# A change to a kernel

A Trainium2 kernel in Tile. Each change is traced through the code before it is run; then its result is given, and at the end why.

## The kernel

This version passes the check below. Parts that the changes do not touch are left out, as marked.

~~~python
import math
from contextlib import ExitStack
import numpy as np
import concourse.bass as bass
import concourse.tile as tile
from concourse import mybir
from concourse._compat import with_exitstack
from concourse.masks import make_identity
F32 = mybir.dt.float32
BF16 = mybir.dt.bfloat16
I32 = mybir.dt.int32
U32 = mybir.dt.uint32
# ... lines 13 to 17 left out
P = 128
B, S, D = 8, 256, 256
NT = B * S // P
H, HD = 16, 16
HP = 32
CTX = 512
XH, XD = 16, 64
E = 8
TOP = S // E
# ... lines 27 to 56 left out
def beyond(ctx: ExitStack, tc: tile.TileContext, out: bass.AP, pos_i, exp_i, xs, packs, yo, stored):
    nc = tc.nc
    one = ctx.enter_context(tc.tile_pool(name="o1", bufs=1))
    work = ctx.enter_context(tc.tile_pool(name="o2", bufs=2))
    mm = ctx.enter_context(tc.tile_pool(name="omm", bufs=2, space=PSUM))
    ident = one.tile([P, P], F32, name="ident")
    make_identity(nc, ident)
    full, tail = FF // P, FF % P
    for t in range(COMMON, TILES):
        xr = work.tile([P, D], F32, tag="xr", name="xr")
        nc.sync.dma_start(xr, xs[bass.ts(t, P), :])
        ps = mm.tile([P, 2, P], F32, tag="tr", name="tr")
        for c in range(2):
            nc.tensor.transpose(ps[:, c, :], xr[:, bass.ts(c, P)], ident)
        xrT = work.tile([P, 2, P], F32, tag="xrT", name="xrT")
        nc.scalar.copy(xrT, ps)
# ... lines 73 to 75 left out
        for g in range(2):
# ... lines 77 to 94 left out
            for i in range(NFC):
                nc.tensor.matmul(
                    y[half], mid[:, i, half], w2[:, i, :], start=i == 0, stop=i == NFC - 1, skip_group_check=True
                )
        yr = work.tile([P, D], F32, tag="yr", name="yr")
        nc.scalar.copy(yr, y)
# ... lines 101 to 124 left out
):
    nc = tc.nc
    const = ctx.enter_context(tc.tile_pool(name="const", bufs=1))
# ... lines 128 to 146 left out
    bs = wa.tile([P, 3, D], F32, name="bias")
# ... lines 148 to 161 left out
    ident = const.tile([P, P], F32, name="ident")
    make_identity(nc, ident)
# ... lines 164 to 170 left out
    nc.vector.tensor_reduce(
        mask4, ident.rearrange("p (g m d) -> p m g d", g=2, m=4), AX.XY, ALU.add
    )
    dens = const.tile([P, 3, NT, H], F32, name="dens")
# ... lines 175 to 199 left out
    def layernorm_T(b, work, mm):
# ... lines 201 to 203 left out
            last = normed(xn[:, t, :], x[:, 2 * b + t, :], mv, rs, t)
        return last, transposed(xn, work, mm, "xnT")
    def product(out, lhsT, rhs, start, stop):
        for h in (slice(0, 64), slice(64, P)):
            nc.tensor.matmul(out[h], lhsT[:, h], rhs, start=start, stop=stop, skip_group_check=True)
    def transposed(rows, work, mm, tag, dst=None):
        ps = mm.tile([P, 2, 2 * P], F32, tag="mm", name="tr")
        for t in range(2):
            for c in range(2):
                nc.tensor.transpose(ps[:, c, t * P : (t + 1) * P], rows[:, t, c * P : (c + 1) * P], ident)
        if dst is None:
            dst = work.tile([P, 2, 2 * P], F32, tag=tag, name=tag)
# ... lines 216 to 231 stand in the diff
            if m % 2:
                nc.scalar.activation(qm[:, m], ps, AF.Copy, scale=masks[:, m : m + 1])
# ... lines 234 to 240 stand in the diff
            for kt in range(2):
                q0 = P if causal and kt else 0
                n = S - q0
                st = scp.tile([P, 2, 2, S], F32, tag="sc", name="st")
                for i in range(2):
                    for g in range(2):
                        rows = slice(64 * g, 64 * g + 64)
                        nc.tensor.matmul(
                            st[:, g, i, :n],
                            kT[rows, c, bass.ts(kt, P)],
                            qm[rows, 2 * mq + i, c, q0:],
                            start=True,
                            stop=True,
                        )
                pT = work.tile([P, 2, 2, S], F32, tag="pT", name="pT", bufs=4)
                kb = {} if bias is None else {"bias": bias[:, kt : kt + 1]}
                nc.scalar.activation(pT[:, :, :, :n], st[:, :, :, :n], AF.Exp, scale=scale, **kb)
                if causal:
                    nc.gpsimd.affine_select(
                        out=pT[:, :, :, :P],
                        in_=pT[:, :, :, :P],
                        compare_op=ALU.is_ge,
                        fill=0.0,
                        base=0,
                        pattern=[[0, 2], [0, 2], [1, P]],
                        channel_multiplier=-1,
# ... lines 267 to 317 stand in the diff
            qc,
            qk.rearrange("p (h d) -> p h d", d=HD),
            cos[:, t, :].unsqueeze(1).to_broadcast([P, 2 * H, HD]),
            ALU.mult,
        )
        qs = work.tile([P, 2 * H, HD], F32, tag="qs", name="qs")
        if layer == 0:
            of = "p (h i s) -> p s h i"
            src, dst = qk.rearrange(of, s=2, i=HD // 2), qs.rearrange("p h (i s) -> p s h i", s=2)
            sn = sin0[:, t, :].rearrange("p (i s) -> p s i", s=2)
        else:
            of = "p (h s i) -> p s h i"
            src, dst = qk.rearrange(of, s=2, i=HD // 2), qs.rearrange("p h (s i) -> p s h i", s=2)
            sn = sin1[:, t, :].rearrange("p (s i) -> p s i", s=2)
        for s in range(2):
            nc.vector.tensor_tensor(
                dst[:, s],
                src[:, 1 - s],
                sn[:, s, :].unsqueeze(1).to_broadcast([P, 2 * H, HD // 2]),
                ALU.mult,
# ... lines 338 to 344 stand in the diff
            if self.layer == 0 and self.b > 1:
                load_x(self.b)
            if self.layer == 1:
                pack(self.b)
        def prepare(self):
            self.head, xnT = layernorm_T(self.b, work, mm)
            yield
            qkr = work.tile([P, 2, 2 * D], F32, tag="qkr", name="qkr")
            for t in range(2):
                cols = bass.ts(t, P)
                def projected(ps, lo, hi):
                    for c in range(2):
                        product(ps, xnT[:, c, cols], self.w[:, c, lo:hi], c == 0, c == 1)
                qk = mm.tile([P, 2 * D], F32, tag="mm", name="qk")
                projected(qk, 0, 2 * D)
                qc, qs = rotary(qk, t, self.layer, work)
                if self.bias is not None:
                    nc.gpsimd.tensor_tensor(qc, qc, self.bias[0][:, t, :], ALU.add)
                (nc.vector if t else nc.gpsimd).tensor_tensor(qkr[:, t, :], qc, qs, ALU.add)
                v = mm.tile([P, 2 * D], F32, tag="mm", name="v")
                projected(v[:, :D], 2 * D, 3 * D)
                put_values(nc.scalar.copy, self.v_pad, t, v[:, :D])
                yield
            self.kT = transposed(qkr[:, :, D:], work, mm, "kT")
            qps = mm.tile([P, 2, S], F32, tag="mm", name="qps")
            for t in range(2):
                for c in range(2):
                    nc.tensor.transpose(qps[:, c, bass.ts(t, P)], qkr[:, t, bass.ts(c, P)], ident)
# ... lines 373 to 385 stand in the diff
                if self.bias is not None:
                    nc.gpsimd.tensor_tensor(xt, xt, self.bias[1], ALU.add)
                ps = mm.tile([P, 2 * D], F32, tag="mm", name="ao")[:, :D]
                for c in range(2):
                    product(ps, attT[:, c, bass.ts(t, P)], self.wo[:, c, :], c == 0, c == 1)
                nc.vector.tensor_tensor(xt, xt, ps, ALU.add)
            yield
    kbias = const.tile([P, B, 2], F32, name="kbias")
    mask4a = const.tile([P, B, 4], F32, name="mask4a")
    tokid = const.tile([P, 2], F32, name="tokid")
    def key_tables():
        tok_i = const.tile([P, 2], I32, name="tok_i")
# ... lines 398 to 403 left out
        for t in range(2):
            hid = small.tile([P, B], F32, tag="hid", name="hid")
            nc.vector.tensor_scalar(hid, seq, tokid[:, t : t + 1], -1.0e12, ALU.is_le, ALU.mult)
            nc.vector.scalar_tensor_tensor(kbias[:, :, t], hid, keyb[:, t : t + 1], alive, ALU.add, ALU.mult)
        nc.vector.tensor_tensor(
            mask4a,
            mask4.unsqueeze(1).to_broadcast([P, B, 4]),
            alive.unsqueeze(2).to_broadcast([P, B, 4]),
            ALU.mult,
        )
    class CrossAttention:
        pieces = 1, 1
        def __init__(self, b, v_pad):
            self.b, self.v_pad = b, v_pad
        def load(self):
            self.kT = work.tile([P, 2, S], F32, tag="memk", name="memk")
            nc.sync.dma_start(self.kT, a["ctx_T"][self.b, :D].rearrange("(c p) t -> p c t", p=P))
            self.mem = work.tile([P, 2, D], F32, tag="memv", name="memv")
            nc.sync.dma_start(self.mem, a["ctx_2048"][self.b, :, D:].rearrange("(t p) f -> p t f", p=P))
        def prepare(self):
            b = self.b
            for t in range(2):
                put_values(nc.gpsimd.tensor_copy, self.v_pad, t, self.mem[:, t, :])
            xn = work.tile([P, 2, D], F32, tag="xn", name="xnx")
            mv, rs = norm_stats([x[:, 2 * b + t, :] for t in range(2)], 1e-5, small, "ln")
            qps = mm.tile([P, 2, S], F32, tag="mm", name="qpsx")
            for t in range(2):
                normed(xn[:, t, :], x[:, 2 * b + t, :], mv, rs, t)
                for c in range(2):
                    nc.tensor.transpose(qps[:, c, bass.ts(t, P)], xn[:, t, bass.ts(c, P)], ident)
# ... lines 434 to 446 stand in the diff
    padv = [padded_values(pads, f"padv{i}", engine) for i, engine in enumerate((nc.vector, nc.gpsimd))]
    work = first.enter_context(tc.tile_pool(name="aw", bufs=2))
    banks = ExitStack()
    mm = banks.enter_context(tc.tile_pool(name="amm", bufs=3, space=PSUM))
    scp = banks.enter_context(tc.tile_pool(name="asc", bufs=2, space=PSUM))
    op = banks.enter_context(tc.tile_pool(name="ao", bufs=1, space=PSUM))
    turned = pads.tile([P, 2, 2 * D], F32, name="turned")
    offset = pads.tile([P, D], F32, name="offset")
    def turn():
        for t in range(2):
            qc, qs = rotary(bs[:, :2, :].rearrange("p i d -> p (i d)"), t, 0, work)
            nc.vector.tensor_tensor(turned[:, t, :], qc, qs, ALU.add)
    def add_up():
        ps = mm.tile([P, 2 * D], F32, tag="mm", name="ps")[:, :D]
        bvw = work.tile([P, 2, P], F32, tag="qc", name="bvw")
        nc.vector.tensor_copy(bvw, bv.unsqueeze(2).to_broadcast([P, 2, P]))
# ... lines 463 to 472 left out
    def expert_tables():
# ... lines 474 to 477 left out
        nc.gpsimd.dma_start(xs.rearrange("(s p) d -> p s d", p=P), zero.unsqueeze(1).to_broadcast([P, TILES, D]))
        nc.gpsimd.dma_start(
            ye[COMMON * P :].rearrange("(s p) d -> p s d", p=P), zero.unsqueeze(1).to_broadcast([P, TILES - COMMON, D])
        )
        nc.gpsimd.dma_start(yo.rearrange("(s p) d -> p s d", p=P), zero.unsqueeze(1).to_broadcast([P, TILES - COMMON + 1, D]))
# ... lines 483 to 488 left out
        kps = mm.tile([P, 2, 2 * P], F32, tag="mm", name="kps")
        keycol = one.tile([P, 2], F32, name="keycol")
        for h in range(2):
            nc.tensor.transpose(kps[:, h, :P], key[:, bass.ts(h, P)], ident)
# ... lines 493 to 498 left out
    def chosen_experts(b0, nb):
        xn = bwork.tile([P, 2 * nb, D], F32, tag="xnb", name="xnb")
        g = bwork.tile([P, nb, 2, E], F32, tag="g", name="g")
        for b in range(nb):
# ... lines 503 to 505 left out
            xnT = transposed(xn[:, 2 * b : 2 * b + 2, :], work, mm, "xnT")
            yield
            lg = mm.tile([P, 2, D], F32, tag="mm", name="lg")
            for t in range(2):
                for c in range(2):
                    product(lg[:, t, :E], xnT[:, c, bass.ts(t, P)], gate[:, c, :], c == 0, c == 1)
            nc.vector.tensor_scalar(g[:, b], lg[:, :, :E], 1e-6, None, ALU.max)
            yield
        gt = bwork.tile([P, 2, nb, E], F32, tag="gt", name="gt")
        for it in range(8):
            cs = mm.tile([P, nb, E], F32, tag="mm", name="cs")
# ... lines 517 to 519 left out
            nc.vector.reciprocal(rc, cs)
            nc.vector.tensor_tensor(g, g, rc.unsqueeze(2).to_broadcast([P, nb, 2, E]), ALU.mult)
# ... lines 522 to 524 left out
            nc.vector.reciprocal(rr, rsum)
            dst = gt.rearrange("p t b e -> p b t e") if it == 7 else g
            nc.vector.tensor_tensor(dst, g, rr.unsqueeze(3).to_broadcast([P, nb, 2, E]), ALU.mult)
            yield
        vps = mm.tile([nb * E, S], F32, tag="mm", name="vps")
        for t in range(2):
            nc.tensor.transpose(vps[:, bass.ts(t, P)], gt[:, t].rearrange("p b e -> p (b e)"), ident)
        v = bwork.tile([nb * E, S], F32, tag="v", name="v")
        nc.scalar.copy(v, vps)
# ... lines 534 to 549 left out
        for _ in range(6):
            yield
        cps = mm.tile([P, 2, 2 * nb], F32, tag="mm", name="cps")
        for k in range(2):
            nc.tensor.transpose(cps[:, k, :], by_half[:, k, :], ident[: 2 * nb, : 2 * nb])
# ... lines 555 to 572 left out
        yield
        for b in range(nb):
# ... lines 575 to 579 left out
            yield
            rps = mm.tile([P, 2, S], F32, tag="mm", name="rps")
# ... lines 582 to 585 left out
            nc.scalar.copy(rT, rps)
            yield
            y = mm.tile([P, 2, D], F32, tag="mm", name="y")
            for e in range(E):
                rows = slice(TOP * (e % 4), TOP * (e % 4) + TOP)
                for c in range(2):
                    nc.tensor.matmul(
                        y[rows, e // 4, :],
# ... lines 594 to 602 left out
            yield
            back = mm.tile([P, 2, D], F32, tag="mm", name="back")
# ... lines 605 to 609 left out
            yield
# ... lines 611 to 644 left out
    def tables_x(wd, wq_x, wout_x, nkrow, nvcol):
        wn = wd.tile([P, 2, 2, XD], F32, name="wn")
        nc.gpsimd.memset(wn, 0.0)
        for k in range(2):
            byk = work.tile([P, XH, XD], F32, tag="pT", name="byk", bufs=4)
            nc.vector.tensor_tensor(
                byk,
                wq_x[:, k, :].rearrange("p (h d) -> p h d", d=XD),
                nkrow.unsqueeze(1).to_broadcast([P, XH, XD]),
# ... lines 654 to 659 left out
        nc.vector.tensor_reduce(own, ident.rearrange("p (g w) -> p g w", g=2), AX.X, ALU.add)
# ... lines 661 to 666 left out
        ps = mm.tile([P, 2, S], F32, tag="mm", name="nvw")
# ... lines 668 to 674 left out
    def beside(n):
        if n:
            yield from units[n - 1].end()
        if n + 1 < len(units):
            yield from units[n + 1].prepare()
    def all_experts():
        for i in range(B // 2):
            while done < 4 * i + 5:
                yield
            yield from chosen_experts(2 * i, 2)
            ready.append(i)
    done, ready = 0, []
    before = units[0].prepare()
    next(before)
    opening = ExitStack()
    opening.enter_context(tc.issue_after(units[0].head.ins))
# ... lines 691 to 699 left out
    for n, u in enumerate(units):
# ... lines 701 to 709 left out
        if n + 1 < len(units) and units[n + 1].__class__ is SelfAttention and units[n + 1].layer == 1:
# ... lines 711 to 716 left out
        m = (units[n - 1].pieces[1] if n else 0) + (units[n + 1].pieces[0] if n + 1 < len(units) else 0)
# ... lines 718 to 748 left out
    pool_s = w_s.enter_context(tc.tile_pool(name="ws", bufs=1))
# ... lines 750 to 752 left out
    def load_shared():
        router = pool_s.tile([P, 2, E], F32, name="router")
        nc.gpsimd.dma_start(router, a["L1_ffn_router_DE"].rearrange("(c p) e -> p c e", p=P))
        xnT = pool_s.tile([P, 2, B * S], F32, name="xnTe")
        ws13 = w_in(pool_s, a["L1_ffn_ws1_DF"], a["L1_ffn_ws3_DF"], "ws13")
        ws2 = w_out(ended(pool_s.tile([P, NFC, D], F32, name="ws2")), a["L1_ffn_ws2_FD"])
        shared.update(router=router, xnT=xnT, ws13=ws13, ws2=ws2)
    def hidden(mid, first, n, pair, silu):
        for i in range(NFC):
# ... lines 762 to 769 left out
            yield nc.vector.tensor_tensor(mid[:fw, i, :n], sl, h3, ALU.mult)
    def hidden_shared(q, pair, silu):
        def first(h, lo):
            for c in range(2):
                nc.tensor.matmul(
                    h, shared["ws13"][:, c, lo : lo + P], shared["xnT"][:, c, bass.ts(q, 2 * S)], start=c == 0, stop=c == 1
# ... lines 776 to 785 left out
    def routed_rows(b, xn, work):
        transposed(xn, work, mm, "", shared["xnT"][:, :, bass.ts(b, S)])
    def routed_scores(b):
        ps = mm.tile([P, 2, D], F32, tag="mm", name="sc")
        for t in range(2):
            for c in range(2):
                product(
                    ps[:, t, :E], shared["xnT"][:, c, bass.ts(2 * b + t, P)], shared["router"][:, c, :], c == 0, c == 1
# ... lines 794 to 822 left out
    def choices():
        best, rank, first, hot, ecol = (route[n] for n in ("best", "rank", "first", "hot", "ecol"))
        def wide(v):
            return v.unsqueeze(2).to_broadcast([P, NT, E])
        nc.vector.tensor_reduce(best, sc, AX.X, ALU.max)
        nc.vector.tensor_tensor(rank, sc, wide(best), ALU.is_equal)
        nc.vector.tensor_tensor(rank, rank, ecol.unsqueeze(1).to_broadcast([P, NT, E]), ALU.mult)
# ... lines 830 to 842 left out
        nc.vector.tensor_copy(route["before"].rearrange("p j e -> p (j e)"), counts[:, n : 2 * n])
        nc.vector.tensor_scalar(route["odd"], counts[:, 2 * n :], P - 0.5, None, ALU.is_lt)
    def null_cross_attention(phase):
        work = phase.enter_context(tc.tile_pool(name="d2", bufs=2))
        scale = XD**-0.5
        def features(dst, w, rows, copy):
            n = w.shape[1]
            for c2 in range(0, nc8, 2):
                ps = mm.tile([P, 2, S], F32, tag="mm", name="fm")
                for i in range(2):
                    for cc in range(n):
                        product(
                            ps[:, i, :], w[:, cc, (c2 + i) * P : (c2 + i + 1) * P], rows[:, cc, :], cc == 0, cc == n - 1
                        )
                copy(dst[:, c2 : c2 + 2, :], ps)
        def keys(b):
            ctxT = ctxs.tile([P, CTX // P, S], F32, tag="ctxT", name="ctxT")
            nc.sync.dma_start(ctxT, a["ctx_T"][b].rearrange("(c p) t -> p c t", p=P))
            kT = work.tile([P, nc8, S], F32, tag="kT", name="kTx", bufs=1)
            features(kT, wkv_x, ctxT, nc.scalar.copy)
            return ctxT, kT
        def vals(ctxT):
            v = work.tile([P, 2, XH, XD], F32, tag="vx", name="vx", bufs=1)
            for t in range(2):
                for hh in range(0, XH, 8):
                    ps = mm.tile([P, 8, XD], F32, tag="mm", name="vps")
# ... lines 869 to 877 left out
                    nc.scalar.copy(v[:, t, hh : hh + 8, :], ps)
            return v
        def queries(xnT):
            nps = mm.tile([P, 2, S], F32, tag="mm", name="nps")
            for k in range(2):
                product(nps[:, 0, :], wn[:, k].rearrange("p g w -> p (g w)"), xnT[:, k, :], k == 0, k == 1)
            qT = work.tile([P, nc8, S], F32, tag="qT", name="qTx", bufs=1)
            features(qT, wq_x, xnT, nc.vector.tensor_copy)
            en = work.tile([P, S], F32, tag="en", name="en")
            nc.scalar.activation(en, nps[:, 0, :], AF.Exp, scale=scale)
            return qT, en
        def weighted(kT, v, qT):
            def exp_scores(c):
                st = scp.tile([P, 2, 2, S], F32, tag="sc", name="stx")
                for kt in range(2):
                    for g in range(2):
                        rows = slice(XD * g, XD * (g + 1))
                        nc.tensor.matmul(
                            st[:, g, kt, :], kT[rows, c, bass.ts(kt, P)], qT[rows, c, :], start=True, stop=True
                        )
                pT = work.tile([P, 2, 2, S], F32, tag="pT", name="pTx", bufs=4)
                nc.scalar.activation(pT, st, AF.Exp, scale=scale)
# ... lines 900 to 902 left out
            oT = work.tile([P, nc8, S], F32, tag="oT", name="oT", bufs=1)
            den = op.tile([P, S], F32, tag="o", name="den")
            def sums(c, both):
                for g in range(2):
                    nc.tensor.matmul(
# ... lines 908 to 912 left out
                        skip_group_check=True,
# ... lines 914 to 917 left out
            for c2 in range(0, nc8, 2):
# ... lines 919 to 923 left out
                o = mm.tile([P, 2, S], F32, tag="mm", name="ox")
                for i, (pT, _) in enumerate(now):
                    for kt in range(2):
                        for g in range(2):
                            nc.tensor.matmul(
                                o[XD * g : XD * (g + 1), i, :],
                                v[:, kt, 2 * (c2 + i) + g, :],
                                pT[:, g, kt, :],
                                start=kt == 0,
                                stop=kt == 1,
                                skip_group_check=True,
                            )
                (nc.vector.tensor_copy if c2 % 4 else nc.scalar.copy)(oT[:, c2 : c2 + 2, :], o)
# ... lines 937 to 939 left out
            return oT, den
        def reciprocals(b, den, en):
            r = work.tile([P, S], F32, tag="rx", name="rx")
            nc.vector.tensor_tensor(r, den, en, ALU.add)
            nc.vector.reciprocal(r, r)
# ... lines 945 to 960 left out
        def in_range():
            for k in range(3):
                v = dens[:, k].rearrange("p t h -> p (t h)")
# ... lines 964 to 968 left out
        def divide(oT, rs):
            for c2 in range(0, nc8, 2):
                (nc.vector if c2 % 4 else nc.gpsimd).tensor_tensor(
                    oT[:, c2 : c2 + 2, :], oT[:, c2 : c2 + 2, :], rs[:, c2 : c2 + 2, :], ALU.mult
                )
        def outward(b, oT, en):
            y = work.tile([P, 2, D], F32, tag="y", name="yx")
            ps = mm.tile([P, 2, D], F32, tag="mm", name="wo")
            for t in range(2):
                cols = bass.ts(t, P)
                product(ps[:, t, :], en[:, cols], nvw, True, False)
                for c in range(nc8):
                    product(ps[:, t, :], oT[:, c, cols], wout_x[:, c, :], False, c == nc8 - 1)
            nc.scalar.copy(y, ps)
# ... lines 983 to 996 left out
        _, xnT = layernorm_T(0, work, mm)
        ctxT, kT = keys(0)
        v = vals(ctxT)
        qT, en = queries(xnT)
        load_shared()
        order = ExitStack()
        for b in range(B):
            more = b + 1 < B
            oT, den = weighted(kT, v, qT)
            if more:
                _, xnT = layernorm_T(b + 1, work, mm)
# ... lines 1008 to 1018 left out
            if more:
                ctxT, kT = keys(b + 1)
# ... lines 1021 to 1028 left out
            divide(oT, rs)
            outward(b, oT, old)
            if more:
                qT, en = queries(xnT)
# ... lines 1033 to 1046 left out
    def token_experts(phase):
        one = phase.enter_context(tc.tile_pool(name="e1", bufs=1))
        work = phase.enter_context(tc.tile_pool(name="e2", bufs=2))
        wts = phase.enter_context(tc.tile_pool(name="e3", bufs=4))
        mm = phase.enter_context(tc.tile_pool(name="emm", bufs=4, space=PSUM))
# ... lines 1052 to 1059 left out
            ps = mm.tile([P, 2 * D], F32, tag="mm", name="out")[:, :D]
# ... lines 1061 to 1090 left out
        for k in range(2):
            nc.vector.tensor_tensor(
                over[:, k * E : (k + 1) * E, :],
                total.unsqueeze(2).to_broadcast([P, E, NT]),
                route["jcol"][:, k * NT : (k + 1) * NT].unsqueeze(1).to_broadcast([P, E, NT]),
# ... lines 1096 to 1116 left out
        def each(v):
            return v.unsqueeze(1).to_broadcast([P, NT, E])
        place, left = one.tile([P, NT, E], F32, name="places"), route["rank"]
        nc.vector.tensor_tensor(place, rank_in, route["before"], ALU.add)
# ... lines 1121 to 1128 left out
        def put_rows(j):
# ... lines 1130 to 1135 left out
            for other in puts:
                tc.declare_no_dep(put.ins, other.ins, reason="other rows")
# ... lines 1138 to 1144 left out
        for k in range(2):
            nc.vector.tensor_tensor(
                past[:, :, k, :],
                tcol.unsqueeze(2).to_broadcast([P, n_at, E - 1]),
                begin[:, k, 1:].unsqueeze(1).to_broadcast([P, n_at, E - 1]),
# ... lines 1150 to 1173 left out
        def rows(t):
            xr = work.tile([P, D], F32, tag="xr", name="xr", bufs=4)
            get = nc.gpsimd.dma_start(xr, xs[bass.ts(t, P), :])
            for put in puts:
                tc.add_manual_dep(get.ins, put.ins.name, landed, reason="a tile's rows come from any token")
# ... lines 1179 to 1193 left out
        def turned(tiles):
            ps = mm.tile([P, 2, 2 * P], F32, tag="mm", name="xrp")
            n = P * len(tiles)
            for i, xr in enumerate(tiles):
                for c in range(2):
                    nc.tensor.transpose(ps[:, c, bass.ts(i, P)], xr[:, bass.ts(c, P)], ident)
            xrT = work.tile([P, 2, 2 * P], F32, tag="xrT", name="xrT")
            nc.scalar.copy(xrT[:, :, :n], ps[:, :, :n])
# ... lines 1202 to 1212 left out
        def outof(t, mid, sets):
            ps = mm.tile([P, 2 * D], F32, tag="mm", name="out")[:, :D]
            for i in range(NFC):
                for k, h in enumerate((slice(0, 64), slice(64, P))):
                    nc.tensor.matmul(
# ... lines 1218 to 1222 left out
                        skip_group_check=True,
                    )
            yr = work.tile([P, D], F32, tag="yr", name="yr")
            nc.scalar.copy(yr, ps)
            nc.scalar.dma_start(ye[bass.ts(t, P), :], yr)
        def slots(order, beside):
            n = len(order)
            xr = [rows(t) for t in order[:2]]
# ... lines 1231 to 1234 left out
            xr = [rows(t) for t in order[2:4]]
            ahead = into(sets[0], xrT[0])
            for i, t in enumerate(order):
# ... lines 1238 to 1242 left out
                if i + 2 < n and i % 2 == 0:
                    xrT += turned(xr)
                    xr = [rows(t) for t in order[i + 4 : i + 6]]
# ... lines 1246 to 1280 left out
def general(ctx: ExitStack, tc: tile.TileContext, a: dict, out: bass.AP):
    nc = tc.nc
    const = ctx.enter_context(tc.tile_pool(name="const", bufs=1))
# ... lines 1284 to 1296 left out
    def attention_weights(layer, bias):
        n = f"l{layer}"
# ... lines 1299 to 1302 left out
        if not bias:
# ... lines 1304 to 1306 left out
        for i, v in enumerate(("bq", "bk", "bv", "bo")):
            nc.scalar.dma_start(bs[0:1, i * D : (i + 1) * D], a[f"L{layer}_attn_{v}"].rearrange("(o d) -> o d", o=1))
# ... lines 1309 to 1324 left out
    ident = const.tile([P, P], F32, name="ident")
    make_identity(nc, ident)
    identb = const.tile([P, P], BF16, name="identb")
    nc.vector.tensor_copy(identb, ident)
# ... lines 1329 to 1367 left out
    def layernorm_T(b, work, mm):
# ... lines 1369 to 1372 left out
        return xn, transposed(xn, work, mm, "xnT")
    def transposed(rows, work, mm, tag, dst=None):
        ps = mm.tile([P, 2, 2 * P], F32, tag="mm", name="tr")
        for t in range(2):
            for c in range(2):
                nc.tensor.transpose(ps[:, c, t * P : (t + 1) * P], rows[:, t, c * P : (c + 1) * P], ident)
        if dst is None:
            dst = work.tile([P, 2, 2 * P], F32, tag=tag, name=tag)
        nc.scalar.copy(dst, ps)
        return dst
    def padded(pool, shift, name):
        t = pool.tile([P, 2, 2 * H, HP], F32, name=name)
        nc.gpsimd.memset(t, 0.0)
        for i in range(2):
            nc.gpsimd.memset(t[:, i, H:, shift : shift + 1], 1.0)
            if shift > HD:
                nc.gpsimd.memset(t[:, i, :H, HD : HD + 1], 1.0)
        return t
    def heads_to_partitions(pad, t, which, ps_pool):
        ps = ps_pool.tile([P, 4, P], F32, tag="mm", name="hT")
        for c in range(4):
            v = pad[:, t, which * H + 4 * c : which * H + 4 * c + 4, :].rearrange("p h w -> p (h w)")
            nc.tensor.transpose(ps[:, c, :], v, ident)
        return ps
    def attention(pad, shift, v_aug, scale, causal, pools):
        work, mm, smp, stp, op = pools
        kT = work.tile([P, 4, S], F32, tag="kT", name="kT")
# ... lines 1400 to 1402 left out
        for t in range(2):
            cols = bass.ts(t, P)
            nc.scalar.copy(kT[:, :, cols], heads_to_partitions(pad, t, 1, mm))
            nc.gpsimd.tensor_copy(kTb[:, :, cols], kT[:, :, cols])
            nc.vector.tensor_copy(qTb[:, :, cols], heads_to_partitions(pad, t, 0, mm))
        for t in range(2):
            nk = P * (t + 1) if causal else S
            for j in range(4):
                for cc in range(2):
                    sm = smp.tile([P, 2, S], F32, tag="sm", name="sm")
                    for i in range(2):
                        c = 2 * cc + i
                        nc.tensor.matmul(
                            sm[:, i, :nk],
                            qTb[HP * j : HP * j + shift, c, bass.ts(t, P)],
                            kTb[HP * j : HP * j + shift, c, :nk],
                            start=True,
                            stop=not causal,
                        )
                        if causal:
                            nc.tensor.matmul(sm[:, i, nk - P : nk], identb, mask_qk, start=False, stop=True)
                    to = pad[:, t, :H, shift].rearrange("p (c j) -> p c j", j=4)
# ... lines 1425 to 1427 left out
            nc.scalar.copy(qT[:, :, bass.ts(t, P)], heads_to_partitions(pad, t, 0, mm))
        o = [op.tile([P, H, HD + 1], F32, tag="o", name="o") for _ in range(2)]
        q0 = P if causal else 0
        n = 2 * S - q0
        def scores(h):
            c, rows = h // 4, slice(HP * (h % 4), HP * (h % 4) + shift + 1)
            st = stp.tile([P, 2 * S], F32, tag="st", name="st")
            pT = work.tile([P, 2 * S], F32, tag="pT", name="pT", bufs=4)
            nc.tensor.matmul(st[:, :S], kT[rows, c, :P], qT[rows, c, :], start=True, stop=not causal)
            if causal:
                nc.tensor.matmul(st[:, :P], identb, mask_kq, start=False, stop=True)
            nc.tensor.matmul(st[:, S:n], kT[rows, c, P:], qT[rows, c, q0:], start=True, stop=not causal)
            if causal:
                nc.tensor.matmul(st[:, S:n], identb, mask_kq, start=False, stop=True)
            nc.scalar.activation(pT[:, :n], st[:, :n], AF.Exp, scale=scale)
            return pT
        def values(h, pT):
            for t in range(2):
                tiles = range(t + 1) if causal else range(2)
                for kt in tiles:
                    at = kt * S + t * P - (q0 if kt else 0)
                    nc.tensor.matmul(
                        o[t][:, h, :], pT[:, at : at + P], v_aug[:, kt, h, :], start=kt == 0, stop=kt == tiles[-1]
                    )
        pTs = [scores(0)]
        for h in range(H):
            if h + 1 < H:
                pTs.append(scores(h + 1))
            values(h, pTs.pop(0))
        return o
    def divided(dst, o, n, width):
        r = small.tile([P, n], F32, tag="den", name="den")
        nc.vector.reciprocal(r, o[:, :, width])
        nc.vector.tensor_tensor(
            dst.rearrange("p (h d) -> p h d", d=width),
            o[:, :, :width],
            r.unsqueeze(2).to_broadcast([P, n, width]),
            ALU.mult,
        )
    def self_attention(b, layer, w, wo, bias, pad, pools):
        work, mm = pools[:2]
        _, xnT = layernorm_T(b, work, mm)
        v_aug = work.tile([P, 2, H, HD + 1], F32, tag="v_aug", name="v_aug")
        nc.gpsimd.memset(v_aug[:, :, :, HD : HD + 1], 1.0)
        for t in range(2):
            cols = bass.ts(t, P)
            def projected(ps, lo, hi):
                if bias is not None:
                    nc.tensor.matmul(ps, onesrow, bias[:, lo:hi], start=True, stop=False)
                for c in range(2):
                    nc.tensor.matmul(
                        ps, xnT[:, c, cols], w[:, c, lo:hi], start=bias is None and c == 0, stop=c == 1
                    )
            qk = mm.tile([P, 2 * D], F32, tag="mm", name="qk")
            projected(qk, 0, 2 * D)
            v = mm.tile([P, 2 * D], F32, tag="mm", name="v")
            projected(v[:, :D], 2 * D, 3 * D)
            nc.scalar.copy(v_aug[:, t, :, :HD], v[:, :D].rearrange("p (h d) -> p h d", d=HD))
            qc = work.tile([P, 2 * H, HD], F32, tag="qc", name="qc")
            nc.vector.tensor_tensor(
                qc,
                qk.rearrange("p (h d) -> p h d", d=HD),
                cos[:, t, :].unsqueeze(1).to_broadcast([P, 2 * H, HD]),
                ALU.mult,
            )
            qs = work.tile([P, 2 * H, HD], F32, tag="qs", name="qs")
            if layer == 0:
# ... lines 1495 to 1501 left out
            for s in range(2):
                nc.vector.tensor_tensor(
                    dst[:, s],
                    src[:, 1 - s],
                    sn[:, s, :].unsqueeze(1).to_broadcast([P, 2 * H, HD // 2]),
# ... lines 1507 to 1509 left out
        o = attention(pad, HD, v_aug, 1.0 / math.sqrt(HD), layer == 1, pools)
        att = work.tile([P, 2, D], F32, tag="att", name="att")
        for t in range(2):
            divided(att[:, t, :], o[t], H, HD)
        attT = transposed(att, work, mm, "attT")
        for t in range(2):
            ps = mm.tile([P, 2 * D], F32, tag="mm", name="ao")[:, :D]
            if bias is not None:
                nc.tensor.matmul(ps, onesrow, bias[:, 3 * D : 4 * D], start=True, stop=False)
            for c in range(2):
                nc.tensor.matmul(
                    ps, attT[:, c, bass.ts(t, P)], wo[:, c, :], start=bias is None and c == 0, stop=c == 1
# ... lines 1522 to 1527 left out
    kbias = const.tile([P, B, 2], F32, name="kbias")
    rscale = math.sqrt(HD)
    for t in range(2):
# ... lines 1531 to 1534 left out
        nc.vector.scalar_tensor_tensor(kbias[:, :, t], hid, kb, alive, ALU.add, ALU.mult)
    def cross_attention(b, pad, pools):
        work, mm = pools[:2]
        mem = work.tile([P, 2, CTX], F32, tag="mem", name="mem")
        nc.sync.dma_start(mem, a["ctx_2048"][b].rearrange("(t p) f -> p t f", p=P))
        v_aug = work.tile([P, 2, H, HD + 1], F32, tag="v_aug", name="v_augx")
        nc.gpsimd.memset(v_aug[:, :, :, HD : HD + 1], 1.0)
        mv, rs = norm_stats([x[:, 2 * b + t, :] for t in range(2)], 1e-5, small, "ln")
        for t in range(2):
            heads = mem[:, t, :].rearrange("p (s h d) -> p s h d", s=2, d=HD)
            nc.gpsimd.tensor_copy(v_aug[:, t, :, :HD], heads[:, 1])
            nc.gpsimd.tensor_scalar(pad[:, t, H:, :HD], heads[:, 0], alive[:, b : b + 1], None, ALU.mult)
            nc.gpsimd.tensor_copy(pad[:, t, H:, HD], kbias[:, b, t : t + 1].to_broadcast([P, H]))
            normed(pad[:, t, :H, :HD], x[:, 2 * b + t, :].rearrange("p (h d) -> p h d", d=HD), mv, rs, t)
        o = attention(pad, HD + 1, v_aug, 1.0 / rscale, False, pools)
        att = work.tile([P, 2, D], F32, tag="att", name="attx")
        for t in range(2):
            divided(att[:, t, :], o[t], H, HD)
            nc.gpsimd.tensor_tensor(x[:, 2 * b + t, :], x[:, 2 * b + t, :], att[:, t, :], ALU.add)
# ... lines 1554 to 1561 left out
    with ExitStack() as phase:
# ... lines 1563 to 1566 left out
        for b in range(B):
            self_attention(b, 0, wqkv0, wo0, bias0, pad_s[b % 2], pools)
            cross_attention(b, pad_x[b % 2], pools)
            if b == 0:
# ... lines 1571 to 1574 left out
                nc.gpsimd.dma_start(
                    xs.rearrange("(s p) d -> p s d", p=P), zero.unsqueeze(1).to_broadcast([P, SLOTS, D])
                )
    def chosen_experts(phase):
        one = phase.enter_context(tc.tile_pool(name="b1", bufs=1))
        work = phase.enter_context(tc.tile_pool(name="b2", bufs=2))
        mm = phase.enter_context(tc.tile_pool(name="bmm", bufs=2, space=PSUM))
# ... lines 1582 to 1586 left out
        for b in range(B):
# ... lines 1588 to 1590 left out
            xnT = transposed(xn[:, 2 * b : 2 * b + 2, :], work, mm, "xnT")
            for t in range(2):
                for c in range(2):
                    nc.tensor.matmul(
                        lg[:, 2 * b + t, :], xnT[:, c, bass.ts(t, P)], gate[:, c, :], start=c == 0, stop=c == 1
# ... lines 1596 to 1599 left out
        for it in range(8):
# ... lines 1601 to 1604 left out
            nc.vector.reciprocal(rc, cs)
            nc.vector.tensor_tensor(g, g, rc.unsqueeze(2).to_broadcast([P, B, 2, E]), ALU.mult)
# ... lines 1607 to 1609 left out
            nc.vector.reciprocal(rr, rsum)
            dst = gt.rearrange("p t b e -> p b t e") if it == 7 else g
            nc.vector.tensor_tensor(dst, g, rr.unsqueeze(3).to_broadcast([P, B, 2, E]), ALU.mult)
        vps = sums.tile([B * E, S], F32, tag="sum", name="vps")
        for t in range(2):
            nc.tensor.transpose(vps[:, bass.ts(t, P)], gt[:, t].rearrange("p b e -> p (b e)"), ident)
        v = one.tile([B * E, S], F32, name="v")
        nc.scalar.copy(v, vps)
# ... lines 1618 to 1634 left out
        for k in range(2):
            nc.tensor.transpose(cps[:, k, :], by_half[:, k, :], ident[: 2 * B, : 2 * B])
# ... lines 1637 to 1642 left out
        kps = mm.tile([P, 2, 2 * P], F32, tag="mm", name="kps")
        keycol = one.tile([P, 2], F32, name="keycol")
        later = one.tile([P, 2, S], F32, name="later")
        for h in range(2):
            nc.tensor.transpose(kps[:, h, :P], key[:, bass.ts(h, P)], ident)
# ... lines 1648 to 1670 left out
        for b in range(B):
# ... lines 1672 to 1676 left out
            rps = mm.tile([P, 2, S], F32, tag="mm", name="rps")
# ... lines 1678 to 1683 left out
            nc.scalar.copy(rT, rps)
            y = yps.tile([P, 2, D], F32, tag="y", name="y")
            for e in range(E):
                rows = slice(TOP * (e % 4), TOP * (e % 4) + TOP)
                for c in range(2):
                    nc.tensor.matmul(
                        y[rows, e // 4, :],
# ... lines 1691 to 1713 left out
    def null_cross_attention(phase):
        one = phase.enter_context(tc.tile_pool(name="d1", bufs=1))
        work = phase.enter_context(tc.tile_pool(name="d2", bufs=2))
        mm = phase.enter_context(tc.tile_pool(name="dmm", bufs=2, space=PSUM))
# ... lines 1718 to 1732 left out
        halves = ident.rearrange("p (g w) -> p g w", g=2)
# ... lines 1734 to 1743 left out
        of_head = ident[:, :XH].rearrange("p (g c) -> p c g", g=2)
        for g in range(2):
            nc.vector.tensor_tensor(
                nval.rearrange("p (c g) d -> p g c d", g=2)[:, g],
                of_head[:, :, g].unsqueeze(2).to_broadcast([P, nc8, XD + 1]),
                nv.unsqueeze(1).to_broadcast([P, nc8, XD + 1]),
# ... lines 1750 to 1754 left out
        nc.vector.tensor_copy(sel, sel8.unsqueeze(2).to_broadcast([P, nc8, P]))
# ... lines 1756 to 1761 left out
        for b in range(B):
            ctxT = work.tile([P, CTX // P, S], F32, tag="ctxT", name="ctxT")
            nc.sync.dma_start(ctxT, a["ctx_T"][b].rearrange("(c p) t -> p c t", p=P))
            kT = work.tile([P, nc8, S], F32, tag="kT", name="kTx")
# ... lines 1766 to 1768 left out
            def features(dst, dstb, w, rows, copy):
                n = w.shape[1]
                for c2 in range(0, nc8, 2):
                    ps = mm.tile([P, 2, S], F32, tag="mm", name="fm")
                    for i in range(2):
                        for cc in range(n):
                            nc.tensor.matmul(
                                ps[:, i, :],
                                w[:, cc, (c2 + i) * P : (c2 + i + 1) * P],
                                rows[:, cc, :],
# ... lines 1779 to 1781 left out
                    copy(dst[:, c2 : c2 + 2, :], ps)
                    nc.gpsimd.tensor_copy(dstb[:, c2 : c2 + 2, :], dst[:, c2 : c2 + 2, :])
            features(kT, kTb, wkv_x, ctxT, nc.scalar.copy)
            v_aug = work.tile([P, 2, XH, XD + 1], F32, tag="v_aug", name="v_augn")
            nc.gpsimd.memset(v_aug[:, :, :, XD : XD + 1], 1.0)
            for t in range(2):
                for hh in range(0, XH, 8):
                    ps = mm.tile([P, 8, XD], F32, tag="mm", name="vps")
# ... lines 1790 to 1798 left out
                    nc.scalar.copy(v_aug[:, t, hh : hh + 8, :XD], ps)
            _, xnT = layernorm_T(b, work, mm)
            features(qT, qTb, wq_x, xnT, nc.vector.tensor_copy)
            shift = shifts[b % 2]
            for t in range(2):
                cols = bass.ts(t, P)
                ns = mm.tile([P, 2 * S], F32, tag="mm", name="ns")[:, :XH]
# ... lines 1806 to 1808 left out
                for g in range(2):
                    rows = slice(XD * g, XD * (g + 1))
# ... lines 1811 to 1819 left out
            tps = mm.tile([P, 4 * S], BF16, tag="mm", name="tps")
# ... lines 1821 to 1824 left out
            scale = XD**-0.5
            nps = mm.tile([P, 2 * S], F32, tag="mm", name="nps")[:, :S]
# ... lines 1827 to 1831 left out
            oT = work.tile([P, nc8, S], F32, tag="oT", name="oT", bufs=1)
            def exp_scores(c):
                pTs = []
                for g in range(2):
                    rows = slice(XD * g, XD * (g + 1))
# ... lines 1837 to 1853 left out
            for c in range(nc8):
                pTs = ahead
# ... lines 1856 to 1873 left out
                ops = mm.tile([P, 2 * S], F32, tag="mm", name="ops")[:, :S]
# ... lines 1875 to 1879 left out
                ps = mm.tile([P, 2 * D], F32, tag="mm", name="wo")[:, :D]
# ... lines 1881 to 1893 left out
    def token_experts(phase):
        one = phase.enter_context(tc.tile_pool(name="e1", bufs=1))
        work = phase.enter_context(tc.tile_pool(name="e2", bufs=2))
        wts = phase.enter_context(tc.tile_pool(name="e3", bufs=2))
        mm = phase.enter_context(tc.tile_pool(name="emm", bufs=2, space=PSUM))
# ... lines 1899 to 1916 left out
        xnT = one.tile([P, 2, B * S], F32, name="xnTe")
# ... lines 1918 to 1953 left out
        count, before = counts[:, 0], counts[:, 1]
# ... lines 1955 to 1973 left out
        rows = one.tile([P, E], F32, name="rowse")
# ... lines 1975 to 2017 left out
            ps = mm.tile([P, 2 * D], F32, tag="mm", name="out")[:, :D]
# ... lines 2019 to 2036 left out
            ps = mm.tile([P, 2, 2 * P], F32, tag="mm", name="xrp")
# ... lines 2038 to 2087 left out
~~~

## The check

Each version is built for the chip and then run in the instruction-level simulator with its race detector on. The run must end, and the outputs must be finite and agree with the reference within bounds. A version can fail by a data race, a semaphore race, a deadlock, NaN or inf, wrong values, a read of memory that it has not written, or a refusal by the build. The simulator fills memory that was never written with NaN and refuses most reads of bytes that still belong to an earlier tile. Tile gives a tile its slot at its first write; tiles of one tag take their slots in the order in which the code first writes them, while other ready work may be reordered; a deadlock over slots is found when the kernel is built.

## Change 1, to the kernel above

~~~diff
--- before.py
+++ after.py
@@ -216,16 +216,11 @@
         nc.scalar.copy(dst, ps)
         return dst
     def padded_values(pool, name, engine):
-        t = pool.tile([P, 2, 8, 4, HP], F32, name=name)
-        engine.memset(t, 0.0)
-        engine.memset(t[:, :, :, 0:4:3, HD : HD + 1], 1.0)
+        t = pool.tile([P, 2, H, HD + 1], F32, name=name)
+        engine.memset(t[:, :, :, HD:], 1.0)
         return t
     def put_values(engine_copy, v_pad, t, v):
-        for g in range(2):
-            engine_copy(
-                v_pad[:, t, :, 3 * g, :HD].rearrange("p (c m) d -> p c m d", c=2),
-                v.rearrange("p (c g m d) -> p g c m d", c=2, g=2, m=4)[:, g],
-            )
+        engine_copy(v_pad[:, t, :, :HD], v.rearrange("p (h d) -> p h d", d=HD))
     def masked_queries(work, ps, masks):
         qm = work.tile([P, 4, 2, S], F32, tag="qm", name="qm")
         for m in range(4):
@@ -234,7 +229,7 @@
             else:
                 nc.vector.tensor_scalar(qm[:, m], ps, masks[:, m : m + 1], None, ALU.mult)
         return qm
-    def attention(kT, qm, v_pad, scale, causal, bias):
+    def attention(kT, qm, v_pad, scale, causal, bias, dens):
         def scores(grp):
             c, mq = divmod(grp, 2)
             pTs = []
@@ -267,51 +262,47 @@
                     )
                 pTs.append(pT)
             return pTs
-        oT = work.tile([P, 4, S], F32, tag="oT", name="oT")
+        att = work.tile([P, 2, D], F32, tag="att", name="att")
         def values(grp, pTs, o):
             c, mq = divmod(grp, 2)
             for kt in range(2):
                 q0 = P if causal and kt else 0
                 for g in range(2):
                     for i in range(2):
-                        nc.tensor.matmul(
-                            o[64 * i : 64 * i + 64, mq, q0:],
-                            v_pad[:, kt, 4 * c + 2 * mq + i, 2 * g : 2 * g + 2, :],
-                            pTs[kt][:, g, i, : S - q0],
-                            start=kt == 0 and g == 0,
-                            stop=kt == 1 and g == 1,
-                            skip_group_check=True,
-                        )
+                        head = 4 * g + 2 * mq + i
+                        for t in range(q0 // P, 2):
+                            for h in range(2):
+                                q = t * P + 64 * h - q0
+                                nc.tensor.matmul(
+                                    o[64 * h : 64 * h + 64, t, head, :],
+                                    pTs[kt][:, g, i, q : q + 64],
+                                    v_pad[:, kt, 8 * c + head, :],
+                                    start=kt == 0,
+                                    stop=kt == 1 or causal and t == 0,
+                                    skip_group_check=True,
+                                )
+        def weighted(c, o):
+            r = dens[:, :, 8 * c : 8 * c + 8]
+            nc.vector.reciprocal(r, o[:, :, :, HD])
+            nc.vector.tensor_tensor(
+                att[:, :, c * P : (c + 1) * P].rearrange("p t (h d) -> p t h d", d=HD),
+                o[:, :, :, :HD],
+                r.unsqueeze(3).to_broadcast([P, 2, 8, HD]),
+                ALU.mult,
+            )
         ahead = scores(0)
         yield
         for grp in range(4):
             now = ahead
             if grp % 2 == 0:
-                o = op.tile([P, 2, S], F32, tag="o", name="o")
+                o = op.tile([P, 2, 8, HD + 1], F32, tag="o", name="o")
             if grp + 1 < 4:
                 ahead = scores(grp + 1)
                 yield
             values(grp, now, o)
             if grp % 2:
-                (nc.vector.tensor_copy if grp == 1 else nc.scalar.copy)(oT[:, grp - 1 : grp + 1, :], o)
-            yield oT
-    def rows_of(oT, dens):
-        att = work.tile([P, 2, D], F32, tag="att", name="att")
-        for t in range(2):
-            ps = mm.tile([P, 4, P], F32, tag="mm", name="oR")
-            for k in range(4):
-                nc.tensor.transpose(ps[:, k, :], oT[:, k, bass.ts(t, P)], ident)
-            rows = ps.rearrange("p k (i g w) -> p (k i g) w", i=2, g=2)
-            r = dens[:, t, :]
-            nc.vector.reciprocal(r, rows[:, :, HD])
-            for c in range(2):
-                nc.vector.tensor_tensor(
-                    att[:, t, c * P : (c + 1) * P].rearrange("p (g m d) -> p m g d", g=2, m=4),
-                    rows[:, 8 * c : 8 * c + 8, :HD].rearrange("p (m g) d -> p m g d", g=2),
-                    r[:, 8 * c : 8 * c + 8].rearrange("p (m g) -> p m g", g=2).unsqueeze(3).to_broadcast([P, 4, 2, HD]),
-                    ALU.mult,
-                )
-        return att
+                weighted(grp // 2, o)
+            yield att
     def rotary(qk, t, layer, work):
         qc = work.tile([P, 2 * H, HD], F32, tag="qc", name="qc")
         nc.vector.tensor_tensor(
@@ -338,7 +329,7 @@
             )
         return qc.rearrange("p h d -> p (h d)"), qs.rearrange("p h d -> p (h d)")
     class SelfAttention:
-        pieces = 4, 3
+        pieces = 4, 2
         def __init__(self, b, layer, w, wo, bias, v_pad):
             self.b, self.layer, self.w, self.wo, self.bias, self.v_pad = b, layer, w, wo, bias, v_pad
         def load(self):
@@ -373,13 +364,12 @@
             self.qm = masked_queries(work, qps, mask4)
             yield
         def core(self):
-            for self.oT in attention(self.kT, self.qm, self.v_pad, 1.0 / math.sqrt(HD), self.layer == 1, None):
+            d = dens[:, 2 * self.layer, 2 * self.b : 2 * self.b + 2]
+            for self.att in attention(self.kT, self.qm, self.v_pad, 1.0 / math.sqrt(HD), self.layer == 1, None, d):
                 yield
         def end(self):
             b = self.b
-            att = rows_of(self.oT, dens[:, 2 * self.layer, 2 * b : 2 * b + 2])
-            yield
-            attT = transposed(att, work, mm, "xnT")
+            attT = transposed(self.att, work, mm, "xnT")
             yield
             for t in range(2):
                 xt = x[:, 2 * b + t, :]
@@ -434,13 +424,13 @@
             self.qm = masked_queries(work, qps, mask4a[:, b, :])
             yield
         def core(self):
-            for self.oT in attention(self.kT, self.qm, self.v_pad, HD**-0.5, False, kbias[:, self.b, :]):
+            d = dens[:, 1, 2 * self.b : 2 * self.b + 2]
+            for self.att in attention(self.kT, self.qm, self.v_pad, HD**-0.5, False, kbias[:, self.b, :], d):
                 yield
         def end(self):
             b = self.b
-            att = rows_of(self.oT, dens[:, 1, 2 * b : 2 * b + 2])
-            for t in range(2):
-                nc.gpsimd.tensor_tensor(x[:, 2 * b + t, :], x[:, 2 * b + t, :], att[:, t, :], ALU.add)
+            for t in range(2):
+                nc.gpsimd.tensor_tensor(x[:, 2 * b + t, :], x[:, 2 * b + t, :], self.att[:, t, :], ALU.add)
             yield
     first = ExitStack()
     pads = first.enter_context(tc.tile_pool(name="pads", bufs=1))
~~~

### Trace

1. The hunks in order.
   - `padded_values` becomes `[P, 2, H, HD + 1]`, with one memset of column `HD` to 1.0.
   - `put_values` becomes one copy per `t` into `:HD`.
   - `attention` gains `dens`. Tile `oT` gives way to `att` `[P, 2, D]`, first written in the core.
   - `values` swaps operands: `pTs` is stationary, `v_pad` is moving, and the output is `o[64h:64h+64, t, head, :]`. The start and stop flags change.
   - `weighted` is new: a reciprocal and a multiply reading `o` in PSUM.
   - `o` becomes `[P, 2, 8, HD + 1]`, tag "o", pool `op` with one buffer.
   - `rows_of` goes, with its PSUM tile of tag "mm" and its four transposes per `t`.
   - `SelfAttention.pieces` goes from 4, 3 to 4, 2. Both `core` methods pass `dens` slices, and both `end` methods use `self.att`.

2. Is all of `v_pad` written before it is read? The memset on `t[:, :, :, HD:]` writes column 16 of all 32 (t, head) pairs. `put_values` writes columns 0 to 15 for each `t`, and `prepare` calls it for t = 0 and t = 1. Together they cover all 17 columns.

3. Do heads match between scores and values? `scores` places at `[g, i]` the product of `kT[64g:64g+64, c]` and `qm[.., 2 * mq + i, c]`, masked by `mask4` over `p (g m d)`. That is head 8c + 4g + 2mq + i. The matmul takes `v_pad[:, kt, 8 * c + head, :]` with `head = 4 * g + 2 * mq + i`. For grp = 0 the heads are 0, 1, 4, 5; for grp = 1 they are 2, 3, 6, 7; grp = 3 gives 10, 11, 14, 15. Each head is produced once, and the natural order of `v` in `put_values` agrees.

4. Are the shapes legal? `pTs[kt][:, g, i, q : q + 64]` has K = 128 and M = 64; `v_pad` supplies N = 17. The output starts at partition 0 or 64. Causal with kt = 1 has q0 = 128, t = 1 only, and q = 0 or 64, inside the 128 columns written by the exp. `weighted` has one PSUM input per Vector instruction, with `r` in SBUF, which suits the engine.

5. Size of `o`: 2 · 8 · 17 = 272 fp32 = 1088 bytes per partition, inside one 2 KiB bank. `op` has one buffer, and all eight heads and both `t` of a tile share one bank.

6. What do the start flags do in that bank? The loop is kt outermost, then g, i, t, h, with `start=kt == 0`. The Trainium skill's PSUM page says that a matmul with `first_mm` clears the written bits of the whole 2 KiB bank on the quadrants it writes, and that a later matmul without it overwrites where the bit is clear. By hand for grp = 0, non-causal, h = 0 (partitions 0 to 63):
   - kt = 0, g = 0, i = 0, t = 0 starts head 0: sets the bits of its 17 columns.
   - kt = 0, t = 1 starts head 0 again at byte 544 of the same bank: clears the bits of (t 0, head 0), then sets its own. The data stays.
   - Six more starts follow for heads 1, 4 and 5. After (t 1, head 5) only that block's 17 columns have bits set.
   - kt = 1, t = 0, head 0, start False: bits clear, so the product overwrites the kt = 0 partial sum.
   - The same loss meets (t 1, head 0), both blocks of heads 1 and 4, and (t 0, head 5). Only (t 1, head 5) adds.
   The h = 1 half behaves identically on partitions 64 to 127. For grp = 1 only (t 1, head 6 + 1 = 7) adds.

7. Could instruction order close this? Placing each (t, head) block's kt = 1 straight after its kt = 0 would, but the code issues all kt = 0 matmuls of a group first. The TensorE page states that matmuls start and complete in program order. Even if the scheduler moved some, nothing printed pairs them up. `skip_group_check=True` mutes the group check, so nothing printed refuses the pattern.

8. Did the removed form avoid it? It used `start=kt == 0 and g == 0` on `o[64 * i .., mq, q0:]`. Within one `values` call each quadrant pair i had one start and the following matmuls covered columns of that same group; the next mq began only after the former one finished. A finished group loses bits but keeps data. The new form is the first to hold several groups open in one bank and quadrant.

9. Numerical effect. For layer 0 non-causal self-attention, seven of eight blocks per group hold only keys 128 to 255, numerator and ones-column alike. `weighted` divides consistently, so the result is a finite softmax over half the keys, differing grossly from attention over 256 keys. In the causal layer, t = 0 has kt = 0 alone and keeps its data, while t = 1 loses keys 0 to 127 for three of four heads.

10. Could it turn non-finite? In cross-attention `kbias` carries -1.0e12 for tokens at or past `seq`. A `seq` between 1 and 128 would leave key tile 1 wholly hidden, so a denominator of 0, a reciprocal of inf, and 0 · inf. The sequence lengths and the use of `in_range` are in lines left out. This is possible, not established, and comes after layer 0's wrong sums.

11. Lifetimes. `att` has two slots under its tag. Unit n writes it in `core` at grp 1 and 3 and reads it in `end(n)`, beside core n + 1, which uses the other slot. Core n + 2 takes the slot after `end(n)`. `o` is read twice by `weighted` before the c = 1 tile reuses the slot, and Tile orders those. No cycle appears.

12. Yields. `attention` still yields once, then seven times. `self.att` is set by the last yield. `SelfAttention.end` now has two yields, matching `pieces = 4, 2`; cross-attention keeps one. `dens[:, 2 * layer, 2b:2b+2]` is `[P, 2, H]`, and `r` is `[P, 2, 8]`, matching `o[:, :, :, HD]`.

13. Weighing: the cleared bits in step 6 arise on every schedule that follows the code, in the first unit, silently. Races, slots, shapes and space show nothing earlier. A zero denominator under masking is the lesser possibility. The forecast is finite but wrong values.

Verdict before the run: it gives wrong values (chance of passing: 4 in 100).

### Result

The version produced NaN or inf.

~~~text
NonfiniteError: dens_111 has 28672 nonfinite elements, 87.5%
~~~

## Trying a fix

Step 6 found this fault: seven of eight blocks lose key tile 0, matching 87.5%, 28672 of 32768. Step 10 likely supplies the nonfinite reciprocals: hidden tile 1 leaves zero denominators. Each bank half needs one start, before all its other matmuls.

~~~diff
--- before.py
+++ after.py
@@ -278,5 +278,5 @@
                                     pTs[kt][:, g, i, q : q + 64],
                                     v_pad[:, kt, 8 * c + head, :],
-                                    start=kt == 0,
+                                    start=mq == kt == g == i == t == 0,
                                     stop=kt == 1 or causal and t == 0,
                                     skip_group_check=True,
~~~

Per `o` tile, only the first matmul of each `h` half clears bits. Every other (t, head) block has its own 17 columns, so kt = 0 overwrites and kt = 1 adds, across both `mq` groups. The risk is order: a matmul of the h = 1 half queued before its start. Its neighbours write the same bank of the same `o` tile, so code order should hold. Slots and space stay unchanged; a hidden second fault remains possible. Chance of passing: 87 in 100.

The patched version passed the check.

The pass confirms the cleared bits as the fault, and the patch cures it, keeping the swapped operands and the loop order and giving up nothing. "Each bank half needs one start" is too strong: a start per block also works if that block's kt = 1 follows before another start there. That tile 1 is hidden rests on unprinted sequence lengths, a guess marked "likely". The patched version was not run on a chip.

## Why change 1 failed

The deciding rule, from the Trainium skill's PSUM page, is the one that step 6 cites: a start clears the written bits of its whole bank on its quadrants. Before the change only one group was open there at a time, and a finished group keeps its data. A chip would be harmed: the page measured the same loss on trn2 with no error raised (this kernel there: not run).

The trace in hindsight. Steps 5 to 7 found the cause; the class was lost in steps 10 and 13. Step 10 derived "a denominator of 0, a reciprocal of inf", then set it aside because it "comes after layer 0's wrong sums", and step 13 called it "the lesser possibility". This assumed that the earliest wrong number is the earliest failure. Finite wrong sums are compared with the reference as outputs, whereas inf or NaN on the way can fail by itself, as `dens` did here when `weighted` read it.

The printed lines pointed there: `hid` carries -1.0e12 for every token at or past `seq`, cross-attention is non-causal, and seven of eight blocks had just been shown to depend on key tile 1 alone. A single batch with `seq` from 1 to 128 would suffice for an infinite reciprocal. The reported seven eighths of 32768 fit key tile 1 being hidden in one batch: `weighted` reads `r` broadcast to `[P, 2, 8, HD]`, which is 32768 elements. Step 9's "finite softmax over half the keys" is said of layer 0 self-attention and does not carry over to cross-attention with key tile 1 hidden.

Step 10's zero denominator needs no separate cause: the patched version restores keys 0 to 127 to the sum.

To carry over. When several accumulation groups share a PSUM bank and quadrant, run the start flags in issue order. Either each group finishes before the next start, or only the first matmul there starts and the groups keep to disjoint columns, or the region is first set to zero and no matmul there starts. If partial sums are lost and the result is a masked softmax denominator, ask whether the surviving keys can all be masked, since that turns wrong values into inf.
